# A change to a kernel

A Trainium2 kernel in raw Bass. Each change is traced through the code before it is run; then its result is given, and at the end why.

## The inputs

The reference program's inputs, by name, type and shape:

~~~text
x: float32 [4, 256, 256]
ctx_512: float32 [4, 256, 64]
g_xattn: float32 [1]
g_ffn: float32 [1]
L0_xattn_W0: float32 [8, 64, 32]
L0_xattn_a_self0: float32 [8, 32]
L0_xattn_a_neigh0: float32 [8, 32]
L0_xattn_b0: float32 [8, 32]
L0_xattn_W1: float32 [8, 256, 32]
L0_xattn_a_self1: float32 [8, 32]
L0_xattn_a_neigh1: float32 [8, 32]
L0_xattn_b1: float32 [8, 32]
L0_ffn_router_w: float32 [16, 256]
L0_ffn_router_bias: float32 [16]
L0_ffn_Wu: float32 [16, 256, 128]
L0_ffn_Wg: float32 [16, 256, 128]
L0_ffn_Wd: float32 [16, 128, 256]
L0_ffn_Su: float32 [1, 256, 256]
L0_ffn_Sg: float32 [1, 256, 256]
L0_ffn_Sd: float32 [1, 256, 256]
~~~

## The kernel

This version passes the check below. Parts that the changes do not touch are left out, as marked.

~~~python
from contextlib import ExitStack
import concourse.bass as bass
from concourse import mybir
F32 = mybir.dt.float32
F32R = mybir.dt.float32r
U32 = mybir.dt.uint32
I32 = mybir.dt.int32
ALU = mybir.AluOpType
ACT = mybir.ActivationFunctionType
AX = mybir.AxisListType
P = 128
HEADS, F_OUT = 8, 32
SLOPE = 0.2
MASK_SCALE = 1.0e10
EPS = 1.0e-5
ROOM = 36.0
EXPERTS, SHARED = 16, 2
STEPS = EXPERTS + SHARED
PAIRS = HEADS // 2
TOP = 2
X_SLOTS, Y_SLOTS, R_SLOTS = 7, 4, 8
UNITS = ((0, 0), (1, 0), (2, 0), (3, 0), (0, 1), (1, 1), (2, 1), (3, 1))
MASK_SLOT = {0: 1, 1: 2, 2: 3}
SLOT = {u: k for k, u in enumerate(UNITS)}
GROUPS = 4
def flamingo_block(nc, x, ctx_t, gates, w0, w1, a_self, a_neigh, b0, b1, router_t, router_bias,
                   wu, wg, su, sg, wd, sd, out):
    B, N, D = x.shape
    T = N // P
    C = D // P
    HF = HEADS * F_OUT
    HO = F_OUT + 1
    F_IN = ctx_t.shape[1]
    LAYERS = 2
    NU = len(UNITS)
    TOKENS = B * N
    TILES = TOKENS * TOP // P + EXPERTS - 1
    SHARED_STEPS = SHARED * B
    EARLY = SHARED_STEPS // 2
    RW = D + 2
    x_rows = nc.dram_tensor("x_rows", [EXPERTS * TOKENS + P, RW], F32)
    y_tok = nc.dram_tensor("y_tok", [Y_SLOTS * P + TOP * TOKENS, D], F32)
    x_view = x.rearrange("g (t p) d -> g p t d", p=P)
    out_view = out.rearrange("g (t p) d -> g p t d", p=P)
    y_view = y_tok[Y_SLOTS * P:Y_SLOTS * P + TOP * TOKENS, :].rearrange("(g p k t) d -> g p (k t d)", g=B, p=P, k=TOP)
    with ExitStack() as ctx:
        def sb(name, shape, dt=F32):
            return ctx.enter_context(nc.sbuf_tensor(name, shape, dt))
        def psum(name, shape):
            return ctx.enter_context(nc.psum_tensor(name, shape, F32))
        def sem(name):
            return ctx.enter_context(nc.semaphore(name))
        ident = sb("ident", [P, P])
        pick = sb("pick", [P, 5, HEADS])
        shift = sb("shift", [P, P])
        earlier = sb("earlier", [P, P], F32R)
        ones = sb("ones", [P, P], F32R)
        seen_f = sb("seen_f", [P, EXPERTS])
        fills = sb("fills", [P, EXPERTS, N // P * B])
        upto = sb("upto", [P, EXPERTS, EXPERTS])
        tile_no = sb("tile_no", [P, 1])
        spare = sb("spare", [P, Y_SLOTS])
        tile_row = sb("tile_row", [P, 1])
        expert_id = sb("expert_id", [P, EXPERTS])
        minus_half = sb("minus_half", [P, T])
# ... lines 66 to 86 left out
        up_w = sb("up_w", [P, STEPS, 2, C * P])
        down_w = sb("down_w", [P, STEPS, D])
# ... lines 89 to 107 left out
        rows_q = sb("rows_q", [P, N])
# ... lines 109 to 133 left out
        r_sum = sb("r_sum", [P, T])
        r_inv = sb("r_inv", [P, T])
        placed = sb("placed", [P, TOP, T, EXPERTS])
        pos_f = sb("pos_f", [P, B, TOP, T])
        pos = sb("pos", [P, B, TOP, T], U32)
        y_row = sb("y_row", [P, R_SLOTS], U32)
        begun = rows_q[:, 0:P].rearrange("p (e n) -> p e n", e=EXPERTS)
        n_tiles = sb("n_tiles", [P, EXPERTS])
        cum_e = rows_t[:].rearrange("p (n e) -> p n e", e=EXPERTS)
        cum = sb("cum", [P, EXPERTS])
        whole = sb("whole", [P, EXPERTS])
        past = sb("past", [P, EXPERTS])
        n_past = sb("n_past", [P, 1])
        off_row = sb("off_row", [P, 1])
        table = sb("table", [P, 2])
        table_i = sb("table_i", [1, 2, TILES + 1], I32)
        last_hat = prob[:].rearrange("p a c n -> p (a c n)")[:, 0:TOP * T * RW].rearrange(
            "p (k t w) -> p k t w", k=TOP, t=T)
        rows_of = [x_hat[:, 0], x_hat[:, 1], x_hat[:, 0], last_hat]
        th, hid_out = a_all[:, 0:2], a_all[:, 2:4]
        hid = w_prod
        x_in = mask_t[:].rearrange("p a c n -> p (a c n)")[:, 0:X_SLOTS * RW].rearrange("p (s w) -> p s w", w=RW)
        xt = sb("xt", [P, 2, C, P])
        th_r, hid_r = (mask[:, i, :].rearrange("p (b q) -> p b q", b=2) for i in range(2))
        h_r, ht_r = (x_less[:, i, :].rearrange("p (b q) -> p b q", b=2) for i in range(2))
        y_sb = pv_t
        y_got = [t[:].rearrange("p a c n -> p (a c n)").rearrange("p (g k f) -> p g k f", g=2, k=TOP)[:, i]
                 for t in (prob, mask_t) for i in range(2)]
        ps_edge = [psum(f"ps_edge{i}", [P, 2, N]) for i in range(2)]
        ps_rows = psum("ps_rows", [P, 2, N])
# ... lines 164 to 168 left out
        ps_route = ps_feat[:].rearrange("p c f -> p (c f)")
# ... lines 170 to 173 left out
        ps_y = [ps_pv[:, 0, :], ps_pv[:, 2, :]]
# ... lines 175 to 179 left out
        up_landed, down_landed = sem("up_landed"), sem("down_landed")
# ... lines 181 to 211 left out
        table_turned, table_i_ready = sem("table_turned"), sem("table_i_ready")
        up_done, tanh_done, q_done = sem("up_done"), sem("tanh_done"), sem("q_done")
        ug_read, down_done, base_ready = sem("ug_read"), sem("down_done"), sem("base_ready")
        tile_landed = [sem(f"tile_landed{i}") for i in range(X_SLOTS)]
        y_sent = [sem(f"y_sent{i}") for i in range(Y_SLOTS)]
        xt_done, xt_out, ug_done = sem("xt_done"), sem("xt_out"), sem("ug_done")
        th_done, hq_done, h_done = sem("th_done"), sem("hq_done"), sem("h_done")
        ht_done, hto_done, y_done, y_ready = sem("ht_done"), sem("hto_done"), sem("y_done"), sem("y_ready")
        y_row_ready = sem("y_row_ready")
        y_landed = [[sem(f"y_landed{g}_{k}") for k in range(TOP)] for g in range(B)]
        added = sem("added")
        rows_out = sem("rows_out")
        block = ctx.enter_context(nc.Block())
        W = B * C * N
        clears = ((EXPERTS * TOKENS + P) * RW + P * W - 1) // (P * W)
        def unit(k):
            return UNITS[k] if 0 <= k < NU else (None, None)
        def graph_after(k, layer):
            a, i = unit(k)
            return a if i == layer else None
        @block.sync
        def _(sp):
            def load_graph(a):
                sp.dma_start(x_res[:, a], x_view[a]).then_inc(x_landed[a], 16)
                sp.dma_start(xc_t[0:F_IN, a, :], ctx_t[a]).then_inc(ctx_landed[a], 16)
# ... lines 237 to 251 left out
            def clear(i):
                w = min(W, (EXPERTS * TOKENS + P) * RW // P - i * W)
                sp.dma_start(flat[i * P * W:i * P * W + P * w].rearrange("(p f) -> p f", p=P), zeros[:, 0:w]
                             ).then_inc(zeroed, 16)
# ... lines 256 to 258 left out
            for k, (routed, shared) in enumerate(((wu, su), (wg, sg))):
                sp.dma_start(up_w[:, 0:EXPERTS, k, :], routed).then_inc(up_landed, 16)
                sp.dma_start(up_w[:, EXPERTS:STEPS, k, :], shared).then_inc(up_landed, 16)
            sp.dma_start(down_w[:, 0:EXPERTS, :], wd).then_inc(down_landed, 16)
            sp.dma_start(down_w[:, EXPERTS:STEPS, :], sd).then_inc(down_landed, 16)
            sp.wait_ge(table_i_ready, 1)
            x_of = [None]
            def load_tile(j):
                if j % 8 == 0:
                    x_of[0] = nc.values_load_multi_w_load_instructions(
                        table_i[0:1, 1, j:min(j + 8, TILES)], engines=[mybir.EngineType.SP], min_val=0,
                        max_val=EXPERTS * TOKENS, skip_runtime_bounds_check_because="tables() makes no larger row")[1]
                if j == 0:
                    for a in range(B):
                        sp.wait_ge(scattered[a], 16 * TOP * T)
                if j >= X_SLOTS:
                    sp.wait_ge(y_row_ready, j - X_SLOTS + 1)
                    sp.wait_ge(y_ready, j - X_SLOTS + 1)
                sp.dma_start(x_in[:, j % X_SLOTS, :], x_rows[bass.ds(x_of[0][j % 8], P), :]
                             ).then_inc(tile_landed[j % X_SLOTS], 16)
            for j in range(TILES):
                load_tile(j)
            for i in range(Y_SLOTS):
                sp.wait_ge(y_sent[i], 16 * len(range(i, TILES, Y_SLOTS)))
            for g in range(B):
                sp.dma_start(y_got[g][:, 0], y_view[g][:, 0:T * D]).then_inc(y_landed[g][0], 16)
# ... lines 285 to 292 left out
        def _(pool):
            steps = [0]
            def link(ins):
                ins.then_inc(pool_step, 1)
                steps[0] += 1
                pool.wait_ge(pool_step, steps[0])
# ... lines 299 to 318 left out
            pool.iota(expert_id[:], pattern=[[1, EXPERTS]], base=0, channel_multiplier=0,
                      allow_small_or_imprecise_dtypes=True).then_inc(const_ready, 1)
            pool.memset(x_t[:], 0.0).then_inc(zeros_ready, 1)
            pool.wait_ge(const_ready, 8)
# ... lines 323 to 333 left out
            def rows_split(k):
                pool.wait_ge(rows_exp, k + 1)
                if k >= 2:
                    pool.wait_ge(edge_ready, PAIRS * (k - 1))
                pool.tensor_tensor(rows_r[:, k % 2], rows_q[:], rows_h[:].bitcast(F32), ALU.subtract
                                   ).then_inc(rows_r_ready, 1)
# ... lines 340 to 354 left out
            def norm_rstd(a):
                pool.wait_ge(n_var_ready, a + 1)
                link(pool.tensor_tensor(n_rstd[:, a], n_var[:, a], minus_half[:], ALU.pow))
                for t in range(T):
                    last = pool.tensor_scalar(n_shift[:, a, t:t + 1], meanvar[:, t, 0:1], n_rstd[:, a, t:t + 1],
                                              -1.0, ALU.mult, ALU.mult)
                last.then_inc(n_rstd_ready, 1)
            def name_rows(a):
                if a == 2:
                    pool.wait_ge(scattered[0], 16 * TOP * T)
                if a == B - 1:
                    pool.wait_ge(pv_done, PAIRS * NU)
                pool.iota(rows_of[a][:, :, :, D], pattern=[[T, TOP], [1, T]], base=Y_SLOTS * P + a * TOP * N,
                          channel_multiplier=TOP * T, allow_small_or_imprecise_dtypes=True).then_inc(rows_named, 1)
            def router_constants():
                pool.affine_select(out=earlier_f, in_=earlier_f, compare_op=ALU.is_gt, fill=0.0, base=0,
                                   pattern=[[1, P]], channel_multiplier=-1).then_inc(router_const, 1)
                pool.affine_select(out=upto[:], in_=upto[:], compare_op=ALU.is_ge, fill=0.0, base=0,
                                   pattern=[[1, EXPERTS], [-1, EXPERTS]], channel_multiplier=0
                                   ).then_inc(router_const, 1)
                for tile, pattern, base, along in (
                        (seen_f, [[TOKENS // P, EXPERTS]], 0, 0), (fills, [[TOKENS, EXPERTS], [P, N // P * B]], 0, 0),
                        (tile_no, [[0, 1]], 0, 1), (tile_row, [[0, 1]], 0, P), (spare, [[P, Y_SLOTS]], 0, 1)):
                    pool.iota(tile[:], pattern=pattern, base=base, channel_multiplier=along,
                              allow_small_or_imprecise_dtypes=True).then_inc(router_const, 1)
                pool.wait_ge(router_const, 1)
                pool.tensor_copy(earlier[:], earlier_f).then_inc(router_const, 1)
                pool.wait_ge(router_const, 7)
                pool.tensor_copy(seen[:, 0], seen_f[:]).then_inc(router_const, 1)
            def scatter(a, ts=range(T)):
                pool.wait_ge(pos_ready, a + 1)
# ... lines 386 to 395 left out
            def send(j):
                pool.wait_ge(y_row_ready, j + 1)
                pool.wait_ge(y_ready, j + 1)
                pool.indirect_dma_start(
                    y_tok[:], bass.IndirectOffsetOnAxis(y_row[:, j % R_SLOTS:j % R_SLOTS + 1], 0),
                    y_sb[:, j % Y_SLOTS, :], None).then_inc(y_sent[j % Y_SLOTS], 16)
            mask_scale(0)
            router_constants()
# ... lines 404 to 430 left out
        def _(act):
            def row_exps(k):
# ... lines 433 to 452 left out
                act.wait_ge(rows_q_ready, k + 1)
                act.activation(rows_h[:], rows_q[:], ACT.Copy, scale=kind[:, 4:5]).then_inc(rows_exp, 1)
            def evict_features(k):
                act.wait_ge(feat_ps, k + 1)
                if k:
                    act.wait_ge(feat_ready, k)
                act.activation(feat_raw[:], ps_feat[:], ACT.Copy).then_inc(raw_ready, 1)
            def evict_t(k):
                act.wait_ge(t_ps, k + 1)
                if k >= 2:
                    act.wait_ge(p_done, HEADS * (k - 1))
                    act.wait_ge(weight_ready, k - 1)
                act.activation(t_nat[:, k % 2].rearrange("p c j h -> p (c j h)"),
                               ps_nat[:, 1, 0:C * 3 * HEADS], ACT.Copy).then_inc(t_nat_ready, 1)
            def evict_pv(k, half):
                act.wait_ge(pv_done, PAIRS * k + 2 * half + 2)
                if k:
                    act.wait_ge(pv_turned, k)
                act.activation(pv_t[:, 2 * half:2 * half + 2], ps_pv[:, 2 * half:2 * half + 2], ACT.Copy
                               ).then_inc(pv_out[half], 1)
# ... lines 473 to 482 left out
            def evict_h1(a):
                act.wait_ge(z_turned, a + 1)
                if a >= 2:
                    act.wait_ge(feat_ps, SLOT[(a - 2, 1)] + 1)
                act.activation(h1_t[:, a % 2].rearrange("p c n -> p (c n)"), ps_mix, ACT.Copy, bias=-1.0
                               ).then_inc(h1_ready, 1)
            def mask_exp(a):
                act.wait_ge(m_scale_ready, a + 1)
                if a:
                    act.wait_ge(mask_turned, a)
                for t in range(T):
                    last = act.activation(mask[:, t], x_less[:, t], ACT.Exp, scale=m_scale[:, a, t:t + 1])
                last.then_inc(mask_ready, 1)
            def take_gate(a):
                act.wait_ge(m_scale_ready, a + 1)
                act.activation(x_res[:, a].rearrange("p t d -> p (t d)"), x_res[:, a].rearrange("p t d -> p (t d)"),
                               ACT.Identity, bias=less_gate[:, 0:1]).then_inc(xg_ready, 1)
            def evict_mask(a):
                act.wait_ge(mask_turned, a + 1)
                act.activation(mask_t[:, a].rearrange("p c n -> p (c n)"), ps_mix, ACT.Copy
                               ).then_inc(mask_t_ready, 1)
            def evict_hat(a):
                act.wait_ge(xhat_turned, a + 1)
                if a == 0:
                    act.wait_ge(zeroed, 16 * clears)
                act.activation(x_t[:, a].rearrange("p c n -> p (c n)"), ps_mix, ACT.Copy
                               ).then_inc(x_t_ready, 1)
# ... lines 510 to 519 left out
            def copy_hat(a):
                act.wait_ge(xhat_ready, a + 1)
                act.activation(rows_of[a][:, 1, :, 0:D], rows_of[a][:, 0, :, 0:D], ACT.Copy
                               ).then_inc(xhat_copied, 1)
            def route_exp(a):
                act.wait_ge(rexp_in, a + 1)
                act.activation(r_exp[:], r_exp[:], ACT.Exp).then_inc(rexp_out, 1)
            def task(k, h):
                before, after = k - 1, k + 1
                gone, routed = graph_after(k - 2, 1), graph_after(k - 3, 1)
                if h == 0 and graph_after(k - 2, 0) is not None:
                    evict_h1(graph_after(k - 2, 0))
                if h == 1 and 0 <= before < NU:
                    evict_pv(before, 1)
                if h == 1 and 0 <= after < NU:
                    row_exps(after)
                if h == 2 and 0 <= k and k in MASK_SLOT:
                    mask_exp(MASK_SLOT[k])
                if h == 7 and k == 3:
                    for a in range(B):
                        take_gate(a)
                if h == 2 and routed is not None:
                    route_exp(routed)
                if h == 2 and gone is not None:
                    hat(gone)
                if h == 5 and gone is not None and after == NU:
                    evict_hat(gone)
                if h == 5 and 0 <= before < NU:
                    elu(before)
                if h == 5 and 0 <= after < NU:
                    evict_t(after)
                if h == 5 and 0 <= k and k in MASK_SLOT:
                    evict_mask(MASK_SLOT[k])
                if h == 5 and gone is not None:
                    if after < NU:
                        evict_hat(gone)
                    copy_hat(gone)
                if h == 6 and 0 <= after < NU:
                    evict_features(after)
                if h == 7 and 0 <= k < NU:
                    evict_pv(k, 0)
            def gate_tanh(s):
                act.wait_ge(up_done, s + 1)
                if s >= 2:
                    act.wait_ge(ug_read, s - 1)
                act.activation(th[:, s % 2], ps_edge[s % 2][:, 0, :], ACT.Tanh, scale=0.5).then_inc(tanh_done, 1)
            def tile_xt(j):
                act.wait_ge(xt_done, j + 1)
                if j >= 2:
                    act.wait_ge(ug_done, j - 1)
                act.activation(xt[:, j % 2], ps_xt[j % 2], ACT.Copy).then_inc(xt_out, 1)
            def tile_tanh(j):
                act.wait_ge(ug_done, j + 1)
                if j >= 2:
                    act.wait_ge(hq_done, j - 1)
                act.activation(th_r[:, j % 2], ps_edge[j % 2][:, 0, 0:P], ACT.Tanh, scale=0.5).then_inc(th_done, 1)
            def tile_ht(j):
                act.wait_ge(ht_done, j + 1)
                if j >= 2:
                    act.wait_ge(y_done, j - 1)
                act.activation(ht_r[:, j % 2], ps_ht[j % 2], ACT.Copy).then_inc(hto_done, 1)
            def tile_y(j):
                act.wait_ge(y_done, j + 1)
                if j >= Y_SLOTS:
                    act.wait_ge(y_sent[j % Y_SLOTS], 16 * (j // Y_SLOTS))
                act.activation(y_sb[:, j % Y_SLOTS], ps_y[j % 2], ACT.Copy,
                               scale=x_in[:, j % X_SLOTS, D + 1:D + 2]).then_inc(y_ready, 1)
            act.dma_start(a_bc[0][1][0:F_IN], a_neigh[0].partition_broadcast(F_IN)).then_inc(gat_landed[0], 16)
            act.dma_start(w_raw[0][F_IN:F_IN + 1, 0, :], b0.partition_broadcast(1)).then_inc(gat_landed[0], 16)
# ... lines 589 to 628 left out
            for i in range(Y_SLOTS):
                act.wait_ge(y_sent[i], 16 * len(range(i, TILES, Y_SLOTS)))
            for g in range(B):
                act.dma_start(y_got[g][:, 1], y_view[g][:, T * D:2 * T * D]).then_inc(y_landed[g][1], 16)
# ... lines 633 to 635 left out
        def _(dve):
            marks = [0, 0]
            def mark(ins):
                ins.then_inc(dve_step, 1)
                marks[0] += 1
            def settle():
                dve.wait_ge(dve_step, marks[0])
            def link(ins):
                mark(ins)
                settle()
            def row_masks():
# ... lines 647 to 660 left out
                dve.scalar_tensor_tensor(t_scale[:], kind[:, 2:3], -SLOPE / (1.0 - SLOPE), t_scale[:],
                                         ALU.mult, ALU.add).then_inc(masks_ready, 1)
            def gat_weights(i, sides=(0, 1)):
                K, c = w_raw[i].shape[0], w_raw[i].shape[1]
                if i == 0:
                    K = F_IN
# ... lines 667 to 710 left out
            def row_maxima(k):
                dve.wait_ge(rows_ready, k + 1)
                if k:
                    dve.wait_ge(t_bias_ready, k)
                dve.tensor_reduce(row_max[:], ps_rows[:, 0], AX.X, ALU.max).then_inc(row_max_ready, 1)
            def feature_weights(k):
                dve.wait_ge(t_nat_ready, k + 1)
                if k >= 2:
                    dve.wait_ge(pv_done, PAIRS * (k - 1))
                dve.tensor_tensor(feat[:, k % 2, :, :, F_OUT], t_nat[:, k % 2, :, 1, :], t_nat[:, k % 2, :, 2, :],
                                  ALU.max).then_inc(weight_ready, 1)
# ... lines 722 to 744 left out
            def add_elu(k):
                a, i = UNITS[k]
                dve.wait_ge(elu_act, k + 1)
                dve.scalar_tensor_tensor(att[:], att[:], 1.0, z[:], ALU.min, ALU.add).then_inc(elu_sum, 1)
                if i == 1:
                    dve.wait_ge(elu_sum, k + 1)
                    dve.wait_ge(xg_ready, a + 1)
                    dve.scalar_tensor_tensor(x_res[:, a], att[:], gate[:, 0:1], x_res[:, a],
                                             ALU.mult, ALU.add).then_inc(x2_ready, 1)
            def norm_stats(a):
                dve.wait_ge(x2_ready, a + 1)
                if a:
                    dve.wait_ge(n_rstd_ready, a)
                moments(x_res[:, a], n_var[:, a], n_var_ready)
# ... lines 759 to 774 left out
            def hot(a):
                if a == 0:
                    dve.wait_ge(router_const, 9)
                else:
                    dve.wait_ge(seen_ready, a)
                link(dve.tensor_tensor(
                    onehot[:, a], expert_id[:].unsqueeze(1).unsqueeze(1).to_broadcast([P, TOP, T, EXPERTS]),
                    top_at[:, :, 0:TOP].rearrange("p t k -> p k t").unsqueeze(3).to_broadcast(
                        [P, TOP, T, EXPERTS]), ALU.is_equal))
                if a:
                    dve.wait_ge(ranks_ready, a)
                dve.tensor_tensor(both_hot[:], onehot[:, a, 0], onehot[:, a, 1], ALU.add).then_inc(hot_ready, 1)
                dve.wait_ge(hot_ready, a + 1)
                link(dve.tensor_tensor(seen[:, a + 1], seen[:, a].bitcast(F32), both_hot[:, 0].bitcast(F32), ALU.add))
                dve.tensor_tensor(seen[:, a + 1], seen[:, a + 1].bitcast(F32), both_hot[:, 1].bitcast(F32), ALU.add
                                  ).then_inc(seen_ready, 1)
            def weigh(a):
                dve.wait_ge(rexp_out, a + 1)
                if a == 2:
                    dve.wait_ge(scattered[0], 16 * TOP * T)
                if a == B - 1:
                    dve.wait_ge(pv_done, PAIRS * NU)
                link(dve.tensor_tensor(weighed[:], onehot[:, a],
                                       r_exp[:].unsqueeze(1).to_broadcast([P, TOP, T, EXPERTS]), ALU.mult))
                link(dve.tensor_reduce(r_top[:], weighed[:], AX.X, ALU.add))
                link(dve.tensor_tensor(r_sum[:], r_top[:, 0], r_top[:, 1], ALU.add))
                link(dve.reciprocal(r_inv[:], r_sum[:]))
                dve.scalar_tensor_tensor(rows_of[a][:, :, :, D + 1], r_top[:], half_gate[:, 0:1],
                                         r_inv[:].unsqueeze(1).to_broadcast([P, TOP, T]), ALU.mult, ALU.mult
                                         ).then_inc(weighed_ready, 1)
            def positions(a):
                dve.wait_ge(ranks_ready, a + 1)
                ranks = ps_rank[:, 0:T * EXPERTS].rearrange("p (t e) -> p t e", t=T)
                link(dve.tensor_tensor(placed[:], onehot[:, a],
                                       ranks.unsqueeze(1).to_broadcast([P, TOP, T, EXPERTS]), ALU.mult))
                link(dve.tensor_reduce(pos_f[:, a], placed[:], AX.X, ALU.add))
                settle()
                dve.tensor_copy(pos[:, a], pos_f[:, a]).then_inc(pos_ready, 1)
            def tables():
                F = N // P * B
                counts = ps_rank[:, T * EXPERTS:(T + 1) * EXPERTS]
                link(dve.tensor_tensor(begun, counts.unsqueeze(2).to_broadcast([P, EXPERTS, F]),
                                       fills[:], ALU.is_gt))
                link(dve.tensor_reduce(n_tiles[:], begun, AX.X, ALU.add))
                link(dve.tensor_tensor(cum_e, upto[:],
                                       n_tiles[:].unsqueeze(1).to_broadcast([P, EXPERTS, EXPERTS]), ALU.mult))
                link(dve.tensor_reduce(cum[:], cum_e, AX.X, ALU.add))
                link(dve.tensor_scalar(whole[:], cum[:], tile_no[:, 0:1], None, ALU.is_le))
                mark(dve.tensor_reduce(table[:, 0:1], whole[:], AX.X, ALU.add))
                link(dve.tensor_tensor(past[:], whole[:], n_tiles[:], ALU.mult))
                link(dve.tensor_reduce(n_past[:], past[:], AX.X, ALU.add))
                link(dve.scalar_tensor_tensor(off_row[:], n_past[:], -float(P), tile_row[:], ALU.mult, ALU.add))
                link(dve.scalar_tensor_tensor(table[:, 1:2], table[:, 0:1], float(TOKENS), off_row[:],
                                              ALU.mult, ALU.add))
                mark(dve.tensor_scalar(table[:, 1:2], table[:, 1:2], float(EXPERTS * TOKENS), None, ALU.min))
                dve.tensor_scalar(table[:, 0:1], table[:, 0:1], float(EXPERTS - 1), None, ALU.min
                                  ).then_inc(table_ready, 1)
            def whole_tables():
                dve.wait_ge(table_turned, 1)
                dve.tensor_copy(table_i[:], ps_route[0:1, 0:2 * P].rearrange("p (k q) -> p k q", k=2)[:, :, 0:TILES + 1]
                                ).then_inc(table_i_ready, 1)
            def task(k, h):
                before, after = k - 1, k + 1
                done, gone, routed = (graph_after(k - n, 1) for n in (1, 2, 3))
                if h == 0 and 0 <= after < NU:
                    row_maxima(after)
                if h == 0 and routed is not None:
                    top_two_in(routed)
                if h == 1 and routed is not None:
                    top_two(routed)
                    hot(routed)
                if h == 2 and routed is not None:
                    weigh(routed)
                if h == 3 and routed is not None:
                    positions(routed)
                if k == 0 and h in (3, 5):
                    gat_weights(1, (h // 2 - 1,))
                if k == 1 and h == 3:
                    mask_stats(3)
                if h == 4 and 0 <= before < NU:
                    normalise(before)
                if h == 6 and 0 <= before < NU:
                    add_elu(before)
                if h == 6 and 0 <= after < NU:
                    feature_weights(after)
                if h == 7 and done is not None and after < NU:
                    norm_stats(done)
            def shared_step(s):
                u, gt = ps_edge[s % 2][:, 0, :], ps_edge[s % 2][:, 1, :]
                dve.wait_ge(tanh_done, s + 1)
                dve.scalar_tensor_tensor(hid[:, s % 2], th[:, s % 2], 1.0, u, ALU.add, ALU.mult).then_inc(q_done, 1)
                dve.wait_ge(q_done, s + 1)
                if s >= 2:
                    dve.wait_ge(down_done, s - 1)
                dve.scalar_tensor_tensor(hid_out[:, s % 2], hid[:, s % 2], half_gate[:, 0:1], gt, ALU.mult, ALU.mult
                                         ).then_inc(ug_read, 1)
            def base(g, ts=range(T)):
                dve.wait_ge(down_done, SHARED * (g + 1))
                at = slice(ts[0], ts[-1] + 1)
                dve.tensor_tensor(x_res[:, g, at], ps_acc[g % 2][:, at], x_res[:, g, at], ALU.add).then_inc(base_ready, 1)
            def result_rows(j):
                if j >= R_SLOTS:
                    dve.wait_ge(y_sent[j % Y_SLOTS], 16 * ((j - R_SLOTS) // Y_SLOTS + 1))
                dve.tensor_tensor(y_row[:, j % R_SLOTS:j % R_SLOTS + 1], x_in[:, j % X_SLOTS, D:D + 1],
                                  spare[:, j % Y_SLOTS:j % Y_SLOTS + 1], ALU.max).then_inc(y_row_ready, 1)
            def tile_hid(j):
                u, gt = ps_edge[j % 2][:, 0, 0:P], ps_edge[j % 2][:, 0, P:2 * P]
                dve.wait_ge(th_done, j + 1)
                dve.scalar_tensor_tensor(hid_r[:, j % 2], th_r[:, j % 2], 1.0, u, ALU.add, ALU.mult
                                         ).then_inc(hq_done, 1)
                dve.wait_ge(hq_done, j + 1)
                if j >= 2:
                    dve.wait_ge(ht_done, j - 1)
                dve.tensor_tensor(h_r[:, j % 2], hid_r[:, j % 2], gt, ALU.mult).then_inc(h_done, 1)
            def bring(g, k, ts=range(T)):
                dve.wait_ge(y_landed[g][k], 16)
# ... lines 891 to 901 left out
            def last_half():
                dve.wait_ge(added, 1)
                dve.tensor_tensor(x_res[:, B - 1, T - 1], ps_acc[1][:, T - 1], x_res[:, B - 1, T - 1], ALU.add
                                  ).then_inc(rows_out, 1)
# ... lines 906 to 933 left out
            positions(2)
            top_two_in(3)
            top_two(3)
            hot(3)
            weigh(3)
            positions(3)
            shared_step(1)
            tables()
            shared_step(2)
            whole_tables()
            base(0)
            shared_step(3)
            base(1)
            for j in range(TILES):
                tile_hid(j)
                result_rows(j)
            settle()
            for s in range(EARLY, SHARED_STEPS - 1):
                shared_step(s)
            base(2)
            for k in range(TOP):
# ... lines 955 to 964 left out
        def _(pe):
            nat_free = [None, None, None]
            def take(bank, sem_of_reader, value):
                if nat_free[bank] is not None:
                    pe.wait_ge(*nat_free[bank])
                nat_free[bank] = (sem_of_reader, value)
            def four_turns(src, done):
                for t in range(T):
                    for c in range(C):
                        last = pe.transpose(ps_mix[:, c * N + t * P:c * N + (t + 1) * P],
                                            src[:, t, c * P:(c + 1) * P], ident[:])
                last.then_inc(done, 1)
            def turn_mask(a):
                pe.wait_ge(mask_ready, a + 1)
                take(0, mask_t_ready, a + 1)
                four_turns(mask, mask_turned)
            def rows(k):
                a, i = UNITS[k]
                pe.wait_ge(gat_ready, i + 1)
                if i == 0:
                    pe.wait_ge(ctx_landed[a], 16)
                else:
                    pe.wait_ge(h1_ready, a + 1)
                if k:
                    pe.wait_ge(rows_q_ready, k)
                chunks = w_raw[i].shape[1]
                for c in range(chunks):
                    src = xc_t[:, a, :] if i == 0 else h1_t[:, a % 2, c, :]
                    last = pe.matmul(ps_rows[:, 0], w_rows[i][:, c, :], src, start=(c == 0), stop=(c == chunks - 1))
                last.then_inc(rows_ready, 1)
            def own_maxima(k):
                pe.wait_ge(row_max_ready, k + 1)
                pe.matmul(ps_own, shift[:], row_max[:], start=True, stop=True).then_inc(own_max_ready, 1)
            def features(k):
                a, i = UNITS[k]
# ... lines 1000 to 1009 left out
            def spread_t(k):
                pe.wait_ge(rows_q_ready, k + 1)
                take(1, t_nat_ready, k + 1)
                W = 3 * HEADS
# ... lines 1014 to 1051 left out
            def turn_z(k, a):
                pe.wait_ge(elu_sum, k + 1)
                take(0, h1_ready, a + 1)
                four_turns(att, z_turned)
            def turn_hat(a):
                pe.wait_ge(xhat_ready, a + 1)
                take(0, x_t_ready, a + 1)
                four_turns(rows_of[a][:, 0], xhat_turned)
# ... lines 1060 to 1069 left out
            def ranks(a):
                pe.wait_ge(hot_ready, a + 1)
                if a:
                    pe.wait_ge(seen_ready, a)
                    pe.wait_ge(pos_ready, a)
                else:
                    pe.wait_ge(rows_q_ready, NU)
                for t in range(T):
                    todo = [(earlier, both_hot[:, t]), (ones, seen[:, a])] + [(ones, both_hot[:, s]) for s in range(t)]
                    for j, (w, m) in enumerate(todo):
                        last = pe.matmul(ps_rank[:, t * EXPERTS:(t + 1) * EXPERTS], w[:], m,
                                         start=(j == 0), stop=(j == len(todo) - 1))
                if a == B - 1:
                    pe.wait_ge(seen_ready, B)
                    last = pe.matmul(ps_rank[:, T * EXPERTS:(T + 1) * EXPERTS], ones[:], seen[:, B], start=True,
                                     stop=True)
                last.then_inc(ranks_ready, 1)
            def turn_table():
                pe.wait_ge(table_ready, 1)
                take(2, table_i_ready, 1)
                for k in range(2):
                    last = pe.matmul(ps_route[0:1, k * P:(k + 1) * P], table[:, k:k + 1], ident[:], start=True, stop=True)
                last.then_inc(table_turned, 1)
            def task(k, j):
                before, after, later = k - 1, k + 1, k + 2
                gone, routed = graph_after(k - 2, 1), graph_after(k - 3, 1)
                if j == 0 and 0 <= before < NU:
                    turn_pv(before)
                if j == 0 and routed is not None:
                    ranks(routed)
                if j == 1 and gone is not None:
                    turn_hat(gone)
                if j == 1 and after < NU:
                    features(after)
                    spread_t(after)
                if j == 1 and k in MASK_SLOT:
                    turn_mask(MASK_SLOT[k])
                if j == 2 and later < NU:
                    rows(later)
                if j == 2 and gone is not None:
                    route(gone)
                if j == 3 and graph_after(before, 0) is not None:
                    turn_z(before, graph_after(before, 0))
            def up(s):
                g, e = s // SHARED, EXPERTS + s % SHARED
                if EARLY <= s < EARLY + 2:
                    pe.wait_ge(h_done, TILES)
                if s >= 2:
                    pe.wait_ge(ug_read, s - 1)
                for k in range(2):
                    for c in range(C):
                        last = pe.matmul(ps_edge[s % 2][:, k, :], up_w[:, e, k, c * P:(c + 1) * P],
                                         x_t[:, g, c, :], start=(c == 0), stop=(c == C - 1))
                last.then_inc(up_done, 1)
            def down(s):
                g, e = s // SHARED, EXPERTS + s % SHARED
                pe.wait_ge(ug_read, s + 1)
                if s == EARLY:
                    pe.wait_ge(y_ready, TILES)
                for t in range(T):
                    last = pe.matmul(ps_acc[g % 2][:, t, :], hid_out[:, s % 2, t * P:(t + 1) * P], down_w[:, e, :],
                                     start=(s % SHARED == 0 and t == 0), stop=(s % SHARED == SHARED - 1 and (g < B - 1 or t < T - 1)),
                                     skip_group_check=True)
                last.then_inc(down_done, 1)
            def add_results():
                for k in range(TOP):
                    pe.wait_ge(y_landed[B - 1][k], 16)
                    if k == 0:
                        pe.wait_ge(base_ready, B)
                    last = pe.matmul(ps_acc[1][:, T - 1], ident[:], y_got[B - 1][:, k, (T - 1) * D:T * D],
                                     start=False, stop=(k == TOP - 1), skip_group_check=True)
                last.then_inc(added, 1)
            def turn_tile(j):
                pe.wait_ge(tile_landed[j % X_SLOTS], 16 * (j // X_SLOTS + 1))
                if j >= 2:
                    pe.wait_ge(xt_out, j - 1)
                for c in range(C):
                    last = pe.transpose(ps_xt[j % 2][:, c, :], x_in[:, j % X_SLOTS, c * P:(c + 1) * P], ident[:])
                last.then_inc(xt_done, 1)
            def tile_up(j, e):
                pe.wait_ge(xt_out, j + 1)
                if j >= 2:
                    pe.wait_ge(h_done, j - 1)
                to = ps_edge[j % 2][:, 0, :].rearrange("p (k f) -> p k f", k=2)
                for c in range(C):
                    last = pe.matmul(to, xt[:, j % 2, c, :], up_w[:, bass.ds(e, 1), :, c * P:(c + 1) * P],
                                     start=(c == 0), stop=(c == C - 1))
                last.then_inc(ug_done, 1)
            def turn_h(j):
                pe.wait_ge(h_done, j + 1)
                if j >= 2:
                    pe.wait_ge(hto_done, j - 1)
                pe.transpose(ps_ht[j % 2], h_r[:, j % 2], ident[:]).then_inc(ht_done, 1)
            def tile_down(j, e):
                pe.wait_ge(hto_done, j + 1)
                if j == 0:
                    pe.wait_ge(base_ready, EARLY // SHARED)
                if j >= 2:
                    pe.wait_ge(y_ready, j - 1)
                pe.matmul(ps_y[j % 2], ht_r[:, j % 2], down_w[:, bass.ds(e, 1), :], start=True, stop=True
                          ).then_inc(y_done, 1)
            pe.wait_ge(const_ready, 8)
            rows(0)
            own_maxima(0)
            features(0)
            turn_mask(0)
            spread_t(0)
# ... lines 1177 to 1192 left out
            route(2)
            pe.wait_ge(up_landed, 64)
            pe.wait_ge(down_landed, 32)
            up(0)
            turn_hat(3)
            ranks(2)
            route(3)
            down(0)
            ranks(3)
            up(1)
            up(2)
            down(1)
            turn_table()
            up(3)
            pe.wait_ge(table_i_ready, 1)
            experts = []
            def load_experts(n):
                experts.extend(nc.values_load_multi_w_load_instructions(
                    table_i[0:1, 0, 8 * n:min(8 * n + 8, TILES)], engines=[mybir.EngineType.PE], min_val=0,
                    max_val=EXPERTS - 1,
                    skip_runtime_bounds_check_because="tables() takes the smaller of it and the last expert")[1])
            load_experts(0)
            down(2)
            down(3)
            turn_tile(0)
            for j in range(TILES + 2):
                if j + 1 < TILES:
                    turn_tile(j + 1)
                if j < TILES:
                    tile_up(j, experts[j])
                if j % 8 == 4 and j + 4 < TILES:
                    load_experts(j // 8 + 1)
                if 0 <= j - 1 < TILES:
                    turn_h(j - 1)
                if 0 <= j - 2 < TILES:
                    tile_down(j - 2, experts[j - 2])
            for s in range(EARLY, SHARED_STEPS):
                up(s)
                if s > EARLY:
                    down(s - 1)
            down(SHARED_STEPS - 1)
            add_results()
def kernel(**inputs):
# ... lines 1236 to 1241 left out
    def by_row_chunk(w):
        e, d, f = w.shape
        return w.reshape(e, d // p, p, f).transpose(2, 0, 1, 3).reshape(p, e, (d // p) * f)
    def shared_up(w):
        return by_row_chunk(w[0].reshape(w.shape[1], -1, p).transpose(1, 0, 2))
# ... lines 1247 to 1268 left out
    for name, v in laid.items():
        v = _np.ascontiguousarray(v)
        arrays[f"in_{name}"] = v
        args.append(nc.dram_tensor(f"in_{name}", v.shape, _mybir.dt.from_np(v.dtype), kind="ExternalInput").ap())
    args.append(nc.dram_tensor("out", a["x"].shape, _mybir.dt.from_np(a["x"].dtype), kind="ExternalOutput").ap())
# ... lines 1274 to 1276 left out
~~~

## The check

Each version is built for the chip and then run in the instruction-level simulator with its race detector on. The run must end, and the outputs must be finite and agree with the reference within bounds. A version can fail by a data race, a semaphore race, a deadlock, NaN or inf, wrong values, a read of memory that it has not written, or a refusal by the build. The simulator fills memory that was never written with NaN and refuses most reads of bytes that still belong to an earlier tile. The race detector takes semaphore waits and drains, with what follows from them, as order. Queue order serves between TensorE's matmuls and transposes, except in the row-tile case below; on another engine it does not order a compute instruction's write after an earlier compute instruction's read, whatever the distance. It also counts as data races, when nothing orders them, two engines on one PSUM bank and 32-partition quadrant, reads included; two matmuls from different row tiles of one tiling mode into one bank and quadrant; and two Pool instructions in which different Q7 cores both read or both write the same 16 partitions, the cores being counted from each operand's start partition. A wait on an engine's compute instruction covers its earlier compute instructions. Most reads of SBUF or PSUM bytes last written under another tensor's name are refused, padding included.

## Change 1, to the kernel above

~~~diff
--- before.py
+++ after.py
@@ -18,7 +18,8 @@
 STEPS = EXPERTS + SHARED
 PAIRS = HEADS // 2
 TOP = 2
-X_SLOTS, Y_SLOTS, R_SLOTS = 7, 4, 8
+HALF = P // 2
+X_SLOTS, Y_SLOTS, R_SLOTS, W_SLOTS = 7, 4, 8, 3
 UNITS = ((0, 0), (1, 0), (2, 0), (3, 0), (0, 1), (1, 1), (2, 1), (3, 1))
 MASK_SLOT = {0: 1, 1: 2, 2: 3}
 SLOT = {u: k for k, u in enumerate(UNITS)}
@@ -34,7 +35,7 @@
     LAYERS = 2
     NU = len(UNITS)
     TOKENS = B * N
-    TILES = TOKENS * TOP // P + EXPERTS - 1
+    TILES = (TOKENS * TOP // HALF + EXPERTS) // 2
     SHARED_STEPS = SHARED * B
     EARLY = SHARED_STEPS // 2
     RW = D + 2
@@ -56,7 +57,7 @@
         earlier = sb("earlier", [P, P], F32R)
         ones = sb("ones", [P, P], F32R)
         seen_f = sb("seen_f", [P, EXPERTS])
-        fills = sb("fills", [P, EXPERTS, N // P * B])
+        fills = sb("fills", [P, EXPERTS, TOKENS // HALF])
         upto = sb("upto", [P, EXPERTS, EXPERTS])
         tile_no = sb("tile_no", [P, 1])
         spare = sb("spare", [P, Y_SLOTS])
@@ -137,7 +138,7 @@
         pos_f = sb("pos_f", [P, B, TOP, T])
         pos = sb("pos", [P, B, TOP, T], U32)
         y_row = sb("y_row", [P, R_SLOTS], U32)
-        begun = rows_q[:, 0:P].rearrange("p (e n) -> p e n", e=EXPERTS)
+        begun = rows_q[:].rearrange("p (e n) -> p e n", e=EXPERTS)
         n_tiles = sb("n_tiles", [P, EXPERTS])
         cum_e = rows_t[:].rearrange("p (n e) -> p n e", e=EXPERTS)
         cum = sb("cum", [P, EXPERTS])
@@ -146,7 +147,7 @@
         n_past = sb("n_past", [P, 1])
         off_row = sb("off_row", [P, 1])
         table = sb("table", [P, 2])
-        table_i = sb("table_i", [1, 2, TILES + 1], I32)
+        table_i = sb("table_i", [1, 2, 2 * TILES], I32)
         last_hat = prob[:].rearrange("p a c n -> p (a c n)")[:, 0:TOP * T * RW].rearrange(
             "p (k t w) -> p k t w", k=TOP, t=T)
         rows_of = [x_hat[:, 0], x_hat[:, 1], x_hat[:, 0], last_hat]
@@ -154,6 +155,8 @@
         hid = w_prod
         x_in = mask_t[:].rearrange("p a c n -> p (a c n)")[:, 0:X_SLOTS * RW].rearrange("p (s w) -> p s w", w=RW)
         xt = sb("xt", [P, 2, C, P])
+        up_now = sb("up_now", [P, W_SLOTS, 2, C * P])
+        down_now = sb("down_now", [P, W_SLOTS, D])
         th_r, hid_r = (mask[:, i, :].rearrange("p (b q) -> p b q", b=2) for i in range(2))
         h_r, ht_r = (x_less[:, i, :].rearrange("p (b q) -> p b q", b=2) for i in range(2))
         y_sb = pv_t
@@ -215,6 +218,7 @@
         tile_landed = [sem(f"tile_landed{i}") for i in range(X_SLOTS)]
         y_sent = [sem(f"y_sent{i}") for i in range(Y_SLOTS)]
         xt_done, xt_out, ug_done = sem("xt_done"), sem("xt_out"), sem("ug_done")
+        picked = sem("picked")
         th_done, hq_done, h_done = sem("th_done"), sem("hq_done"), sem("h_done")
         ht_done, hto_done, y_done, y_ready = sem("ht_done"), sem("hto_done"), sem("y_done"), sem("y_ready")
         y_row_ready = sem("y_row_ready")
@@ -264,18 +268,21 @@
             sp.wait_ge(table_i_ready, 1)
             x_of = [None]
             def load_tile(j):
-                if j % 8 == 0:
-                    x_of[0] = nc.values_load_multi_w_load_instructions(
-                        table_i[0:1, 1, j:min(j + 8, TILES)], engines=[mybir.EngineType.SP], min_val=0,
+                if j % 4 == 0:
+                    x_of[0] = [nc.values_load_multi_w_load_instructions(
+                        table_i[0:1, 1, i * TILES + j:i * TILES + j + 4], engines=[mybir.EngineType.SP], min_val=0,
                         max_val=EXPERTS * TOKENS, skip_runtime_bounds_check_because="tables() makes no larger row")[1]
+                        for i in range(2)]
                 if j == 0:
                     for a in range(B):
                         sp.wait_ge(scattered[a], 16 * TOP * T)
                 if j >= X_SLOTS:
                     sp.wait_ge(y_row_ready, j - X_SLOTS + 1)
                     sp.wait_ge(y_ready, j - X_SLOTS + 1)
-                sp.dma_start(x_in[:, j % X_SLOTS, :], x_rows[bass.ds(x_of[0][j % 8], P), :]
-                             ).then_inc(tile_landed[j % X_SLOTS], 16)
+                for i in range(2):
+                    sp.dma_start(x_in[HALF * i:HALF * (i + 1), j % X_SLOTS, :],
+                                 x_rows[bass.ds(x_of[0][i][j % 4], HALF), :]
+                                 ).then_inc(tile_landed[j % X_SLOTS], 16)
             for j in range(TILES):
                 load_tile(j)
             for i in range(Y_SLOTS):
@@ -373,8 +380,8 @@
                                    pattern=[[1, EXPERTS], [-1, EXPERTS]], channel_multiplier=0
                                    ).then_inc(router_const, 1)
                 for tile, pattern, base, along in (
-                        (seen_f, [[TOKENS // P, EXPERTS]], 0, 0), (fills, [[TOKENS, EXPERTS], [P, N // P * B]], 0, 0),
-                        (tile_no, [[0, 1]], 0, 1), (tile_row, [[0, 1]], 0, P), (spare, [[P, Y_SLOTS]], 0, 1)):
+                        (seen_f, [[TOKENS // P, EXPERTS]], 0, 0), (fills, [[TOKENS, EXPERTS], [HALF, TOKENS // HALF]], 0, 0),
+                        (tile_no, [[0, 1]], 0, 1), (tile_row, [[0, 1]], 0, HALF), (spare, [[P, Y_SLOTS]], 0, 1)):
                     pool.iota(tile[:], pattern=pattern, base=base, channel_multiplier=along,
                               allow_small_or_imprecise_dtypes=True).then_inc(router_const, 1)
                 pool.wait_ge(router_const, 1)
@@ -811,7 +818,7 @@
                 settle()
                 dve.tensor_copy(pos[:, a], pos_f[:, a]).then_inc(pos_ready, 1)
             def tables():
-                F = N // P * B
+                F = TOKENS // HALF
                 counts = ps_rank[:, T * EXPERTS:(T + 1) * EXPERTS]
                 link(dve.tensor_tensor(begun, counts.unsqueeze(2).to_broadcast([P, EXPERTS, F]),
                                        fills[:], ALU.is_gt))
@@ -823,7 +830,7 @@
                 mark(dve.tensor_reduce(table[:, 0:1], whole[:], AX.X, ALU.add))
                 link(dve.tensor_tensor(past[:], whole[:], n_tiles[:], ALU.mult))
                 link(dve.tensor_reduce(n_past[:], past[:], AX.X, ALU.add))
-                link(dve.scalar_tensor_tensor(off_row[:], n_past[:], -float(P), tile_row[:], ALU.mult, ALU.add))
+                link(dve.scalar_tensor_tensor(off_row[:], n_past[:], -float(HALF), tile_row[:], ALU.mult, ALU.add))
                 link(dve.scalar_tensor_tensor(table[:, 1:2], table[:, 0:1], float(TOKENS), off_row[:],
                                               ALU.mult, ALU.add))
                 mark(dve.tensor_scalar(table[:, 1:2], table[:, 1:2], float(EXPERTS * TOKENS), None, ALU.min))
@@ -831,7 +838,7 @@
                                   ).then_inc(table_ready, 1)
             def whole_tables():
                 dve.wait_ge(table_turned, 1)
-                dve.tensor_copy(table_i[:], ps_route[0:1, 0:2 * P].rearrange("p (k q) -> p k q", k=2)[:, :, 0:TILES + 1]
+                dve.tensor_copy(table_i[:], ps_route[0:1, 0:2 * P].rearrange("p (k q) -> p k q", k=2)[:, :, 0:2 * TILES]
                                 ).then_inc(table_i_ready, 1)
             def task(k, h):
                 before, after = k - 1, k + 1
@@ -877,6 +884,14 @@
                     dve.wait_ge(y_sent[j % Y_SLOTS], 16 * ((j - R_SLOTS) // Y_SLOTS + 1))
                 dve.tensor_tensor(y_row[:, j % R_SLOTS:j % R_SLOTS + 1], x_in[:, j % X_SLOTS, D:D + 1],
                                   spare[:, j % Y_SLOTS:j % Y_SLOTS + 1], ALU.max).then_inc(y_row_ready, 1)
+            def pick_weights(j, e):
+                if j >= W_SLOTS:
+                    dve.wait_ge(y_done, j - W_SLOTS + 1)
+                mark(dve.tensor_copy(up_now[:, j % W_SLOTS].rearrange("p k f -> p (k f)"),
+                                     up_w[:, bass.ds(e, 1), :, :].rearrange("p s k f -> p (s k f)")))
+                settle()
+                dve.tensor_copy(down_now[:, j % W_SLOTS], down_w[:, bass.ds(e, 1), :].rearrange("p s d -> p (s d)")
+                                ).then_inc(picked, 1)
             def tile_hid(j):
                 u, gt = ps_edge[j % 2][:, 0, 0:P], ps_edge[j % 2][:, 0, P:2 * P]
                 dve.wait_ge(th_done, j + 1)
@@ -937,14 +952,30 @@
             hot(3)
             weigh(3)
             positions(3)
+            tables()
             shared_step(1)
-            tables()
+            whole_tables()
             shared_step(2)
-            whole_tables()
             base(0)
             shared_step(3)
+            dve.wait_ge(up_landed, 64)
+            dve.wait_ge(down_landed, 32)
+            dve.wait_ge(table_i_ready, 1)
+            of_tile = []
+            def load_experts(n):
+                of_tile.extend(nc.values_load_multi_w_load_instructions(
+                    table_i[0:1, 0, TILES + 8 * n:TILES + 8 * n + 8], engines=[mybir.EngineType.DVE], min_val=0,
+                    max_val=EXPERTS - 1,
+                    skip_runtime_bounds_check_because="tables() takes the smaller of it and the last expert")[1])
+            load_experts(0)
+            for j in range(W_SLOTS - 1):
+                pick_weights(j, of_tile[j])
             base(1)
             for j in range(TILES):
+                if j % 8 == 4 and j + 4 < TILES:
+                    load_experts(j // 8 + 1)
+                if j + W_SLOTS - 1 < TILES:
+                    pick_weights(j + W_SLOTS - 1, of_tile[j + W_SLOTS - 1])
                 tile_hid(j)
                 result_rows(j)
             settle()
@@ -1140,34 +1171,42 @@
                                      start=False, stop=(k == TOP - 1), skip_group_check=True)
                 last.then_inc(added, 1)
             def turn_tile(j):
-                pe.wait_ge(tile_landed[j % X_SLOTS], 16 * (j // X_SLOTS + 1))
+                pe.wait_ge(tile_landed[j % X_SLOTS], 32 * (j // X_SLOTS + 1))
                 if j >= 2:
                     pe.wait_ge(xt_out, j - 1)
                 for c in range(C):
                     last = pe.transpose(ps_xt[j % 2][:, c, :], x_in[:, j % X_SLOTS, c * P:(c + 1) * P], ident[:])
                 last.then_inc(xt_done, 1)
-            def tile_up(j, e):
+            def tile_up(j):
+                pe.wait_ge(picked, j + 1)
                 pe.wait_ge(xt_out, j + 1)
                 if j >= 2:
                     pe.wait_ge(h_done, j - 1)
-                to = ps_edge[j % 2][:, 0, :].rearrange("p (k f) -> p k f", k=2)
                 for c in range(C):
-                    last = pe.matmul(to, xt[:, j % 2, c, :], up_w[:, bass.ds(e, 1), :, c * P:(c + 1) * P],
-                                     start=(c == 0), stop=(c == C - 1))
+                    for i in range(2):
+                        rows_at = slice(HALF * i, HALF * (i + 1))
+                        last = pe.matmul(ps_edge[j % 2][rows_at, 0, :].rearrange("p (k f) -> p k f", k=2),
+                                         xt[:, j % 2, c, rows_at],
+                                         up_w[:, bass.ds(experts[j], 1), :, c * P:(c + 1) * P] if i == 0 else
+                                         up_now[:, j % W_SLOTS, :, c * P:(c + 1) * P],
+                                         start=(c == 0), stop=(c == C - 1))
                 last.then_inc(ug_done, 1)
             def turn_h(j):
                 pe.wait_ge(h_done, j + 1)
                 if j >= 2:
                     pe.wait_ge(hto_done, j - 1)
                 pe.transpose(ps_ht[j % 2], h_r[:, j % 2], ident[:]).then_inc(ht_done, 1)
-            def tile_down(j, e):
+            def tile_down(j):
                 pe.wait_ge(hto_done, j + 1)
                 if j == 0:
                     pe.wait_ge(base_ready, EARLY // SHARED)
                 if j >= 2:
                     pe.wait_ge(y_ready, j - 1)
-                pe.matmul(ps_y[j % 2], ht_r[:, j % 2], down_w[:, bass.ds(e, 1), :], start=True, stop=True
-                          ).then_inc(y_done, 1)
+                for i in range(2):
+                    rows_at = slice(HALF * i, HALF * (i + 1))
+                    last = pe.matmul(ps_y[j % 2][rows_at], ht_r[:, j % 2, rows_at],
+                                     down_w[:, bass.ds(experts[j], 1), :] if i == 0 else down_now[:, j % W_SLOTS, :], start=True, stop=True)
+                last.then_inc(y_done, 1)
             pe.wait_ge(const_ready, 8)
             rows(0)
             own_maxima(0)
@@ -1200,9 +1239,9 @@
             down(0)
             ranks(3)
             up(1)
+            turn_table()
             up(2)
             down(1)
-            turn_table()
             up(3)
             pe.wait_ge(table_i_ready, 1)
             experts = []
@@ -1213,19 +1252,19 @@
                     skip_runtime_bounds_check_because="tables() takes the smaller of it and the last expert")[1])
             load_experts(0)
             down(2)
+            turn_tile(0)
             down(3)
-            turn_tile(0)
             for j in range(TILES + 2):
                 if j + 1 < TILES:
                     turn_tile(j + 1)
                 if j < TILES:
-                    tile_up(j, experts[j])
+                    tile_up(j)
                 if j % 8 == 4 and j + 4 < TILES:
                     load_experts(j // 8 + 1)
                 if 0 <= j - 1 < TILES:
                     turn_h(j - 1)
                 if 0 <= j - 2 < TILES:
-                    tile_down(j - 2, experts[j - 2])
+                    tile_down(j - 2)
             for s in range(EARLY, SHARED_STEPS):
                 up(s)
                 if s > EARLY:
~~~

### Trace

**1. The hunks, in order.**
- Constants: `HALF = 64`, `W_SLOTS = 3`.
- `TILES` changes from `TOKENS * TOP // P + EXPERTS - 1` to `(TOKENS * TOP // HALF + EXPERTS) // 2`.
- `fills`, `begun` and `table_i` get new sizes.
- New buffers `up_now [P,3,2,C*P]` and `down_now [P,3,D]`, and new semaphore `picked`.
- SP `load_tile`: two 64-row DMAs per tile into `x_in`, both on one `tile_landed` semaphore, with two register loads every 4 tiles.
- Pool iotas: `fills` and `tile_row` step by 64.
- DVE `tables`/`whole_tables`: F = 16, factor 64, 2*TILES columns, both called earlier.
- DVE `pick_weights` and `load_experts` are new, called before and inside the tile loop.
- PE `turn_tile` waits for 32s. `tile_up` and `tile_down` are split into two 64-row outputs and read `up_now`/`down_now` for the upper half.
- PE order: `turn_table()` goes before `up(2)`, and `turn_tile(0)` before `down(3)`.

**2. Sizes.** `begun = rows_q[:].rearrange(..., e=EXPERTS)` must match `[P, EXPERTS, F]`. `cum_e` views 16 x 16 = 256 columns and the old F was 8 = T*B. With N = 256, B = 4 and T = 2, TOKENS = 1024, so F = 16 and 16*16 = 256 = N. TILES was 31 and becomes (32+16)//2 = 24, giving 48 half tiles. The worst need is 32 + 15 = 47, which fits. `table_i` holds 48 columns of the 128 in each half of `ps_route`.

**3. Rows in the table.** A half tile q gets expert*1024 - 64*n_past + 64*q, capped at 16384. Reading 64 rows there ends at 16448, inside 16512. A used half tile starts at a multiple of 64 within its expert's 1024 rows, so it stays in them. The values hold.

**4. Register loads.** SP reads `i * TILES + j` for 4 columns. The last is i=1, j=20: columns 44 to 47. DVE reads 24+8n to 31+8n for n = 0, 1, 2, ending at 47. At loop j = 4 it loads tiles 8 to 15 and first uses entry 8 at j = 6. At j = 12 it loads 16 to 23, first used at j = 14. At j = 20, `j + 4 < TILES` is 24 < 24, so no load follows. DVE waits `table_i_ready` before its first load. All indices exist.

**5. Landing counts.** Each tile adds 2*16 to `tile_landed[j % 7]`, and PE waits `32 * (j // X_SLOTS + 1)`: 32 for tile 0, 64 for tile 7. Can tile 7's increments meet tile 0's wait? Its load waits `y_ready >= 1`, which follows `turn_tile(0)`. Only the full 32 passes, and both halves are then in.

**6. Column-split matmuls.** `ps_edge[j % 2][rows_at, 0, :]` starts at partition 0 or 64 with M = 64 and K = 128. These are different column tiles of the whole row range. The Trainium skill's PSUM page says a starting matmul clears the bank only over the 32-partition quadrants written. The halves use quadrants 0-1 and 2-3, so the interleaved groups over c leave each other's bits alone. The moving operands have 2*128 = 256 columns in both arms, and the weights `xt[:, j % 2, c, rows_at]` are [128, 64]. `last` is the i = 1 matmul, and TensorE matmuls complete in program order. The same holds for `ps_y`.

**7. The moved table work.** `tables()` waits on nothing from `up(1)`. `positions(3)` before it needs `ranks(3)`, which PE issues before `up(1)`. `turn_table` waits `table_ready`, then `up(2)` needs `ug_read >= 1`. `whole_tables` sits after `shared_step(1)`, whose `tanh_done >= 2` comes from `up(1)`, issued before `turn_table`. `down(1)` needs `ug_read >= 2`, from `shared_step(1)`. No cycle arises here. `turn_tile(0)` before `down(3)` needs the SP loads, which depend on `table_i_ready` and the scatters. `down(3)` is not among their waits. The placing of `ps_xt` is in left-out lines.

**8. First picks.** `pick_weights(0)` and `(1)` have j < 3, so no `y_done` wait. They write fresh slots 0 and 1 after `up_landed >= 64` and `down_landed >= 32`. `settle()` orders the first copy, and `picked` rises on the second. In the first copy source and destination both have 512 contiguous elements, in the second 256; VectorE may read and write SBUF. These are legal.

**9. Slot reuse of `up_now`/`down_now`.** `pick_weights(j)` for j >= 3 has `dve.wait_ge(y_done, j - W_SLOTS + 1)`. Slot j % 3 was last read by `tile_up(j-3)` and `tile_down(j-3)`, and `y_done >= j-2` means `tile_down(j-3)` is complete. No overwrite race. The price of that wait is the next question: can PE reach `tile_down(j-3)` by the time DVE asks?

**10. DVE and PE loops by hand.** DVE:
- j=0: `pick_weights(2)`, no wait, `picked` = 3. `tile_hid(0)` brings `h_done` to 1. `result_rows(0)`.
- j=1: `j + W_SLOTS - 1` = 3 < 24, so `pick_weights(3)` comes first and waits `y_done >= 1`. Only after it stands `tile_hid(1)`, which would bring `h_done` to 2.

PE:
- j=0: `turn_tile(1)`, `tile_up(0)`.
- j=1: `turn_tile(2)`, `tile_up(1)` (`picked >= 2`), `turn_h(0)` (`h_done >= 1`). `tile_down(-1)` is skipped.
- j=2: `turn_tile(3)`, `tile_up(2)` (`picked >= 3`, `h_done >= 1`), then `turn_h(1)`, which waits `h_done >= 2`. Only after it comes `tile_down(0)`, the first increment of `y_done`.

DVE holds at `y_done >= 1`, and PE holds at `h_done >= 2`.

**11. Is there another source for either count?** `y_done` is incremented only in `tile_down`, and `h_done` only in `tile_hid`. Each engine's stream is in order, so neither can pass its wait. ACT cannot help: `tile_tanh(1)` may finish, but `tile_hid(1)` is still behind `pick_weights(3)`. The general form agrees: DVE trip j needs `tile_down(j-1)`, issued in PE trip j+1 after `turn_h(j)`, which needs `tile_hid(j)` of that same DVE trip. This is independent of timing and data.

**12. Remaining places.** `turn_tile(3)` in PE trip 2 needs `xt_out >= 2` and tile 3 landed; SP's first seven loads need no results, so PE does arrive at `turn_h(1)`. The growth is 6144 + 3072 + 512 bytes of named buffers plus a little for `table_i`. The total cannot be formed, as allocations are left out.

**13. Weighing.** Rows, counts, zero regions and slot protection hold in the printed lines. The cycle between `pick_weights(3)` and `turn_h(1)` is certain on every schedule and is met in the second trip of the tile loop, before any output is written. No earlier race was found. The forecast is that the simulator stops with DVE waiting on `y_done` and PE waiting on `h_done`.

Verdict before the run: it deadlocks (chance of passing: 2 in 100).

### Result

The version deadlocked.

~~~text
DeadlockException: Deadlock detected!
simulate(): machine quiescent with 9 timeline(s) still parked — deadlock:
  Core 0: PE waits for DVE, DVE waits for PE.
  Core 0: PE is stuck at I-3590 (Matmult, kernel.py:1198): h_done (Sem206) is 1 and must be >= 2. DVE I-2283 (TensorTensor, kernel.py:903) would add 1, but comes 5 instructions after I-4519, where DVE is stuck; 22 more instructions would add to it.
  Core 0: DVE is stuck at I-4519 (FusedRegOps, just before kernel.py:890): y_done (Sem209) is 0 and must be >= 1. PE I-3600 (Matmult, kernel.py:1207) would add 1, but comes 4 instructions after I-3590, where PE is stuck; 23 more instructions would add to it.
  Core 0: PL is stuck at I-728 (RegisterMove, just before kernel.py:406): y_ready (Sem210) is 0 and must be >= 1. ACT I-1225 (Activation, kernel.py:592) would add 1, but comes 1 instruction after I-1223, where ACT is stuck; 23 more instructions would add to it.
  Core 0: SP is stuck at I-4479 (FusedRegOps, just before kernel.py:283): y_ready (Sem210) is 0 and must be >= 1. ACT I-1225 (Activation, kernel.py:592) would add 1, but comes 1 instruction after I-1223, where ACT is stuck; 23 more instructions would add to it.
  Core 0: ACT is stuck at I-1223 (Activation, kernel.py:587): ht_done (Sem207) is 1 and must be >= 2. PE I-3590 (Matmult, kernel.py:1198) would add 1, but PE is stuck at it; 22
~~~

## Trying a fix

Step 10 found this fault: DVE's `y_done` 0 against 1 is `pick_weights(3)`, ahead of `tile_hid(1)`; PE's `h_done` 1 against 2 is `turn_h(1)`, ahead of `tile_down(0)`. The repair must issue `tile_hid(j)` before that pick, keeping the three-slot guard.

~~~diff
--- before.py
+++ after.py
@@ -975,8 +975,8 @@
                 if j % 8 == 4 and j + 4 < TILES:
                     load_experts(j // 8 + 1)
+                tile_hid(j)
+                result_rows(j)
                 if j + W_SLOTS - 1 < TILES:
                     pick_weights(j + W_SLOTS - 1, of_tile[j + W_SLOTS - 1])
-                tile_hid(j)
-                result_rows(j)
             settle()
             for s in range(EARLY, SHARED_STEPS - 1):
~~~

`pick_weights(j + 2)` now needs `tile_down(j - 1)` in PE trip j + 1, whose `turn_h(j)` is served by the `tile_hid(j)` just before. `tile_up(j + 1)` there needs a pick from DVE trip j - 1, and `tile_up(j + 2)` comes only in trip j + 2. Counts, space and register loads are unchanged. The remaining risk is a hidden fault in the split matmuls or left-out aliases, so passing is likely. Chance of passing: 87 in 100.

The patched version passed the check.

The pass confirms that the new order ends and that the split matmuls and table moves meet the check; the patched version was not run on a chip. It cures the fault, and the three-slot guard stays. Given up is starting the pick of tile j + 2 ahead of `tile_hid(j)`. "must issue `tile_hid(j)` before that pick" is too strong: a lead of one tile would also break the cycle (not run).

## Why change 1 failed

The deciding rule comes from the code: each stream is in order and each count has one source. Before `tile_hid(j)` PE can have raised `y_done` only to j - 1, while the pick placed ahead of it asks for j. Before the change PE read `up_w` and `down_w` directly, so VectorE had no wait on `y_done` in its tile loop.

A chip would hang too (not run): the debugging page of the Trainium skill lists unsatisfiable semaphore waits as a cause of hangs.

The trace in hindsight. Step 10 decided it, and step 11 gave the general form. The message confirms the two counts that step 10 reached by hand. The recount agrees: 24 tiles, 48 half tiles, 47 at worst, 64 rows ending at 16448 inside 16512, register columns ending at 47, and 6144, 3072 and 512 bytes with D = 256.

The patched version keeps the table moves, the split matmuls and the two loads per tile, and its pass bears out steps 3 to 7 for the simulator. It also settles the space left open in step 12, with the three slots unchanged. Step 7 left the placing of `ps_xt` to unprinted lines and step 12 left the space total to them; the finding used neither.

To carry over. When a prefetch into a ring is placed ahead of the work of the same trip, write its reuse wait as a function of the trip and compare it with the highest count the consumer can reach before that work is done. Here, with the consumer two stages behind, the slots must exceed the lead by at least two if the prefetch stays ahead; issued after the work, with a lead of at least two, it needs them to exceed the lead by only one.
